# A change to a kernel

A Trainium2 kernel in raw Bass. Each change is traced through the code before it is run; then its result is given, and at the end why.

## The inputs

From the reference program:

~~~python
kernel_name = 'mk_adj_resnorm_d1_adj_r2_a04717'
_drawn_inputs = setup_inputs
def setup_inputs(seed: int=0):
    np.random.seed(seed)
    _w = jnp.asarray
    def _rec_inputs():
        import jax
        import jax.numpy as jnp
        _gk = jax.random.key(seed)
        x = -0.0005207 + 1.001 * jax.random.normal(jax.random.fold_in(_gk, 1), (8192, 128), jnp.float32)
        _w = (1.0 + jnp.arange(8192, dtype=jnp.float32)) ** (-0.5)
        _w = _w / _w.mean()
        _pij = jnp.clip(0.000244141 * _w[:, None] * _w[None, :], 0.0, 1.0)
        _a = jax.random.uniform(jax.random.fold_in(_gk, 2), (8192, 8192)) < _pij
        _a = jnp.logical_or(_a, jnp.eye(8192, dtype=bool))
        _af = _a.astype(jnp.float32)
        _af = _af * jax.random.uniform(jax.random.fold_in(_gk, 3), (8192, 8192), jnp.float32, 0.05, 1)
        adj = _af
        return (x, adj)
    x, adj = _rec_inputs()
    def _L0_gnn_setup():
        import jax, jax.numpy as jnp
        import numpy as np
        N, DIM = (8192, 128)
        def _gru_cell(x, h, W_ih, W_hh, b_ih, b_hh):
            gi = x @ W_ih.T + b_ih
            gh = h @ W_hh.T + b_hh
            i_r, i_z, i_n = jnp.split(gi, 3, axis=-1)
            h_r, h_z, h_n = jnp.split(gh, 3, axis=-1)
            r = jax.nn.sigmoid(i_r + h_r)
            z = jax.nn.sigmoid(i_z + h_z)
            n = jnp.tanh(i_n + r * h_n)
            return (1.0 - z) * n + z * h
        key = jax.random.key(seed)
        ks = jax.random.split(key, 8)
        states = jax.random.normal(ks[0], (N, DIM), dtype=jnp.float32)
        adj = jax.random.uniform(ks[1], (N, N), dtype=jnp.float32)
        s = 1.0 / np.sqrt(DIM)
        W_msg = jax.random.uniform(ks[2], (DIM, DIM), minval=-s, maxval=s, dtype=jnp.float32)
        b_msg = jax.random.uniform(ks[3], (DIM,), minval=-s, maxval=s, dtype=jnp.float32)
        W_ih = jax.random.uniform(ks[4], (3 * DIM, DIM), minval=-s, maxval=s, dtype=jnp.float32)
        W_hh = jax.random.uniform(ks[5], (3 * DIM, DIM), minval=-s, maxval=s, dtype=jnp.float32)
        b_ih = jax.random.uniform(ks[6], (3 * DIM,), minval=-s, maxval=s, dtype=jnp.float32)
        b_hh = jax.random.uniform(ks[7], (3 * DIM,), minval=-s, maxval=s, dtype=jnp.float32)
        return {'states': states, 'adj': adj, 'W_msg': W_msg, 'b_msg': b_msg, 'W_ih': W_ih, 'W_hh': W_hh, 'b_ih': b_ih, 'b_hh': b_hh}
    _L0_gnn_all = _L0_gnn_setup()
    _L0_gnn_in = {k: v for k, v in _L0_gnn_all.items() if k in ('W_msg', 'b_msg', 'W_ih', 'W_hh', 'b_ih', 'b_hh')}
    del _L0_gnn_all
    return {'x': x, 'adj': adj, 'L0_gnn_W_msg': _L0_gnn_in['W_msg'], 'L0_gnn_b_msg': _L0_gnn_in['b_msg'], 'L0_gnn_W_ih': _L0_gnn_in['W_ih'], 'L0_gnn_W_hh': _L0_gnn_in['W_hh'], 'L0_gnn_b_ih': _L0_gnn_in['b_ih'], 'L0_gnn_b_hh': _L0_gnn_in['b_hh']}
def setup_inputs(seed=0):
    import zlib
    import numpy as np
    out = dict(_drawn_inputs(seed))
    spreads = {}
    factors = {'L0_gnn_b_msg': 8.0, 'L0_gnn_b_ih': 3.106, 'L0_gnn_b_hh': 4.993}
    for name, (base, spread) in spreads.items():
        noise = np.random.default_rng([zlib.crc32(name.encode()), seed]).standard_normal(out[name].shape)
        drawn = base * np.exp(spread * noise) if base else spread * noise
        out[name] = jnp.asarray(drawn.astype(out[name].dtype))
    for name, factor in factors.items():
        out[name] = (out[name] * factor).astype(out[name].dtype)
    return out
~~~

## The kernel

This version passes the check below. Parts that the changes do not touch are left out, as marked.

~~~python
import concourse.bass as bass
from concourse import mybir
from contextlib import ExitStack
def gated_graph_layer(nc, x, adj, w_msg, b_msg, w_ih, w_hh, b_ih, b_hh, out):
    fp32 = mybir.dt.float32
    f32r = mybir.dt.float32r
    ALU = mybir.AluOpType
    ACT = mybir.ActivationFunctionType
    LANES = 32
    P = 128
    QUADS = P // LANES
    N, D = x.shape
    SPAN = N // QUADS
    BLOCKS = SPAN // LANES
    PER = 4
    SPLIT = PER - 1
    TILES = BLOCKS // PER
    ROWS = PER * P
    GROUPS = ROWS // LANES
    CHUNKS = 4
    QUARTERS = 4
    PIECES = BLOCKS // PER
    PIECES_CHUNK = PIECES // CHUNKS
    COLS = PIECES_CHUNK * PER * LANES
    RAW = 2
    RING = 4
# ... lines 27 to 33 stand in the diff
    WIDTH = ROWS // HALVES
    KEEP_MSG = 6
    KEEP_SUM = 8
    VE_QUADS = (0, 1)
    ACT_QUADS = (2, 3)
# ... lines 39 to 43 left out
    out_v = out.rearrange("(t p h) d -> t p h d", h=QUADS, t=TILES)
    def chunk_count(t, q):
        return CHUNK_INC * (CHUNKS // RAW * t + q // RAW + (1 if q % RAW else 0))
    def end_quad(h):
        return end_rows[h // 2][:, h * D:(h + 1) * D]
    def part(c):
# ... lines 50 to 59 stand in the diff
        return (SPLIT, SPLIT - 1, SPLIT, 2)[s % PER]
    def vector_blocks(s):
        return range(pool_blocks(s), split_blocks(s))
    def ve_lows(s):
        return sum(len(vector_blocks(k)) for k in range(s)) if s >= 0 else ve_lows(s + PIECES) - VE_TILE
    VE_TILE = sum(len(vector_blocks(k)) for k in range(PIECES))
    ctx = ExitStack()
    with ctx:
        def sb(name, shape, dt=fp32):
            return ctx.enter_context(nc.sbuf_tensor(name, shape, dt))
        def bank(name):
            return ctx.enter_context(nc.psum_tensor(name, [P, ROWS], fp32))
        def sem(name):
            return ctx.enter_context(nc.semaphore(name))
        raw = sb("raw", [P, RAW, GROUPS, COLS])
        turned = sb("turned", [P, RING, PER, ROWS])
        highs = [sb(f"high{k}", [P, split_blocks(PER - HALVES + k) * ROWS], f32r) for k in range(HALVES)]
        lows_of = [sb(f"low{k}", [P, split_blocks(PER - HALVES + k) * ROWS], f32r) for k in range(HALVES)]
        x_high = sb("x_high", [P, TILES, SPLIT * D], f32r)
        x_low = sb("x_low", [P, TILES, SPLIT * D], f32r)
        x_whole = sb("x_whole", [P, QUARTERS, SPLIT, D])
        x_high_last = sb("x_high_last", [P, QUARTERS, D], f32r)
# ... lines 82 to 88 stand in the diff
        state_high = sb("state_high", [P, ROWS], f32r)
        state_low = sb("state_low", [P, ROWS], f32r)
        msg_high, msg_low = state_high, state_low
        end_high, end_low = highs[0][:, 0:ROWS], lows_of[0][:, 0:ROWS]
        end_r, end_n, end_z = (turned[:, 0, k, :] for k in range(3))
# ... lines 94 to 96 left out
        rstd = sb("rstd", [P, QUADS])
        var_eps = sb("var_eps", [P, QUADS])
        four_eps = sb("four_eps", [P, QUADS])
        zero = sb("zero", [P, QUADS])
        waited = sb("waited", [P, 1])
# ... lines 102 to 116 stand in the diff
        ps_r = bank("ps_r")
# ... lines 118 to 136 stand in the diff
        high_copied = sem("high_copied")
        ve_low_done = sem("ve_low_done")
        high_used = sem("high_used")
        piece_used = sem("piece_used")
        ident_done = sem("ident_done")
        consts_done = sem("consts_done")
        w_turned = sem("w_turned")
        w_done = sem("w_done")
# ... lines 145 to 156 stand in the diff
        r_mm = sem("r_mm")
        z_mm = sem("z_mm")
        n_mm = sem("n_mm")
# ... lines 160 to 176 left out
        normed = sem("normed")
        normed_ve = sem("normed_ve")
        stored = sem("stored")
        block = ctx.enter_context(nc.Block())
        @block.sync
        def _(sp):
            def load_x(q):
                for h in SP_BANDS:
                    sp.dma_start(x_stage[LANES * h:LANES * (h + 1), x_blocks(q), :],
                                 x_v[h, :, x_blocks(q), :]).then_inc(x_in[q], 16)
            def load_half(k):
                cols = slice(k * HALF, (k + 1) * HALF)
# ... lines 189 to 199 stand in the diff
                    sp.dma_start(raw[LANES * h:LANES * (h + 1), slot, :, :],
                                 adj_v[h, t, :, :, q * COLS:(q + 1) * COLS]).then_inc(raw_in[slot], 16)
            def next_chunk(t, q):
                sp.wait_ge(piece_turned, PIECES * t + PIECES_CHUNK * (q - RAW + 1))
                load_chunk(t, q)
            def load_rows(t):
                if not isinstance(t, int) or t:
                    sp.wait_ge(state_turned, t)
                sp.dma_start(rows[:, :, :], rows_v[t]).then_inc(rows_in, 16)
# ... lines 209 to 232 stand in the diff
                next_chunk(1, q)
                if q == 0:
                    load_rows(1)
            with sp.Fori(2, TILES) as t:
                for q in range(CHUNKS):
                    if q == 2:
                        store(t - 2)
                    next_chunk(t, q)
# ... lines 241 to 265 stand in the diff
                    if k % (PIECES_CHUNK // HALVES) == 0:
# ... lines 267 to 274 stand in the diff
                    if vector_blocks(s - RING):
                        ve.wait_ge(ve_low_done, VE_TILE * t + ve_lows(s - RING + 1))
                src = raw[:, q % RAW, :, k * PER * LANES:(k + 1) * PER * LANES]
                dst = turned[:, s % RING, :, :].rearrange("p b (g c) -> p g b c", c=LANES)
                nc.vector.transpose(dst, src).then_inc(piece_turned, 1)
            def subtract_low(t, s, b, first):
                done = VE_TILE * t + ve_lows(s) + b - pool_blocks(s)
                ve.wait_ge(high_copied, done + 1)
                if not first or s >= HALVES:
                    ve.wait_ge(piece_used, PIECES * t + s - HALVES + 1)
                nc.vector.tensor_tensor(lows_of[s % HALVES][:, b * ROWS:(b + 1) * ROWS], turned[:, s % RING, b, :],
                                        ps_high[:, :], ALU.subtract).then_inc(ve_low_done, 1)
            def lows(t, s, first):
                for back in range(LAG, LAG + 2):
# ... lines 289 to 292 left out
                    for b in vector_blocks(piece):
                        if b - pool_blocks(piece) == back - LAG:
                            subtract_low(tile, piece, b, first and k >= 0)
            def early(t, s):
                if s == 15:
                    ve.wait_ge(state_high_done, t + 1)
# ... lines 299 to 305 stand in the diff
                if s == 9:
                    ve.wait_ge(r_done, u + 1)
                    if not isinstance(u, int) or u:
                        ve.wait_ge(stored, 16 * u)
                    nc.vector.scalar_tensor_tensor(mixed, ps_r[:, :], 1.0, half_hn,
                                                   ALU.add, ALU.mult).then_inc(gated, 1)
                if s == 10:
                    ve.wait_ge(gated, u + 1)
                    ve.wait_ge(n_mm, u + 1)
                    nc.vector.tensor_tensor(mixed, ps_n[:, :], mixed, ALU.add).then_inc(cand_in, 1)
                if s == 11:
                    ve.wait_ge(z_done, u + 1)
                    nc.vector.scalar_tensor_tensor(ps_h[:, :], tanh_z, 3.0, ps_h[:, :],
                                                   ALU.add, ALU.mult).then_inc(state_scaled, 1)
                    ve.wait_ge(cand_done, u + 1)
                    nc.vector.scalar_tensor_tensor(mixed, tanh_z, 1.0, ps_n[:, :],
                                                   ALU.subtract, ALU.mult).then_inc(cand_scaled, 1)
                    ve.wait_ge(state_scaled, u + 1)
                    ve.wait_ge(cand_scaled, u + 1)
                    nc.vector.tensor_tensor(mixed, ps_h[:, :], mixed, ALU.subtract).then_inc(total_done, 1)
                if s == 14:
                    ve.wait_ge(sum_turned, u + 1)
                    for h in range(QUADS):
                        nc.vector.bn_stats(stats[:, h, :], ps_m[:, h * D:(h + 1) * D]).then_inc(stats_done, 1)
                    ve.wait_ge(stats_done, QUADS * (u + 1))
                    nc.vector.tensor_copy(waited[:, :], zero[:, 0:1])
# ... lines 332 to 340 stand in the diff
                    ve.wait_ge(msg_high_done, TILES + c)
                    nc.vector.tensor_tensor(end_low[:, part(c)], agg[:, part(c)], end_high[:, part(c)].bitcast(fp32),
                                            ALU.subtract).then_inc(msg_done, 1)
                ve.wait_ge(stored, 16 * LAST)
                ve.wait_ge(hn_done, TILES)
                for c in range(HALVES):
                    ve.wait_ge(r_done, TILES + c)
                    nc.vector.scalar_tensor_tensor(mixed[:, part(c)], end_r[:, part(c)], 1.0, half_hn[:, part(c)],
                                                   ALU.add, ALU.mult).then_inc(gated, 1)
                for c in range(HALVES):
                    ve.wait_ge(n_mm, TILES)
                    ve.wait_ge(gated, TILES + c)
                    nc.vector.tensor_tensor(mixed[:, part(c)], ps_n[:, part(c)], mixed[:, part(c)],
                                            ALU.add).then_inc(cand_in, 1)
# ... lines 355 to 362 left out
                for c in range(HALVES):
                    ve.wait_ge(state_scaled, TILES + c)
                    ve.wait_ge(cand_scaled, TILES + c)
                    nc.vector.tensor_tensor(mixed[:, part(c)], ps_h[:, part(c)], mixed[:, part(c)],
                                            ALU.subtract).then_inc(total_done, 1)
# ... lines 368 to 371 left out
                ve.wait_ge(stats_done, QUADS * TILES)
                nc.vector.tensor_copy(waited[:, :], zero[:, 0:1])
                for h in range(QUADS):
                    nc.vector.bn_aggr(moments[:, h, :], stats[:, h, :]).then_inc(moments_done, 1)
                ve.wait_ge(moments_done, QUADS * TILES)
                ve.wait_ge(rstd_done, TILES)
                for h in VE_QUADS:
# ... lines 379 to 405 stand in the diff
                    turn(t, s, False)
                    lows(t, s, False)
                    gru(t - 1, s)
                    early(t, s)
            for s in range(PIECES - LAG, PIECES):
# ... lines 411 to 414 left out
        def _(act):
            def load_x(q):
                for h in ACT_BANDS:
                    act.dma_start(x_stage[LANES * h:LANES * (h + 1), x_blocks(q), :],
                                  x_v[h, :, x_blocks(q), :]).then_inc(x_in[q], 16)
            def load_half(k):
                cols = slice(k * HALF, (k + 1) * HALF)
# ... lines 422 to 432 stand in the diff
                    act.dma_start(raw[LANES * h:LANES * (h + 1), slot, :, :],
                                  adj_v[h, t, :, :, q * COLS:(q + 1) * COLS]).then_inc(raw_in[slot], 16)
            def next_chunk(t, s, last):
                q, k = divmod(s, PIECES_CHUNK)
                if k == PIECES_CHUNK - 1:
                    act.wait_ge(piece_turned, PIECES * t + s + 1)
# ... lines 439 to 442 left out
            def round_high(t, s, first):
                act.wait_ge(piece_turned, PIECES * t + s + 1)
                if not first or s >= HALVES:
                    act.wait_ge(high_used, PIECES * t + s - HALVES + 1)
# ... lines 447 to 453 left out
            def copy_high(t, s, b, first):
# ... lines 455 to 458 left out
                nc.scalar.activation(ps_high[:, :], highs[s % HALVES][:, b * ROWS:(b + 1) * ROWS].bitcast(fp32),
                                     ACT.Copy).then_inc(high_copied, 1)
            def copy_highs(t, s, first):
                for back in range(2):
# ... lines 463 to 466 left out
                    for b in vector_blocks(piece):
                        if b - pool_blocks(piece) == back:
                            copy_high(tile, piece, b, first and k >= 0)
            def early(t, s):
                if s == 13:
                    act.wait_ge(state_turned, t + 1)
# ... lines 473 to 488 stand in the diff
                    act.wait_ge(r_mm, u + 1)
                    nc.scalar.activation(ps_r[:, :], ps_r[:, :], ACT.Tanh, bias=half_bias[:, 0:1],
                                         scale=0.5).then_inc(r_done, 1)
                if s == 9:
                    act.wait_ge(z_mm, u + 1)
                    act.wait_ge(gated, u + 1)
                    nc.scalar.activation(tanh_z, ps_z[:, :], ACT.Tanh, bias=half_bias[:, 1:2],
                                         scale=0.5).then_inc(z_done, 1)
                    act.wait_ge(cand_in, u + 1)
                    nc.scalar.activation(ps_n[:, :], mixed, ACT.Tanh,
                                         bias=bias[:, B_IN:B_IN + 1]).then_inc(cand_done, 1)
                if s == 15:
                    act.wait_ge(shift_done, u + 1)
                    for h in range(QUADS):
# ... lines 503 to 518 stand in the diff
                    nc.scalar.activation(end_r[:, part(c)], ps_r[:, part(c)], ACT.Tanh, bias=half_bias[:, 0:1],
                                         scale=0.5).then_inc(r_done, 1)
                act.wait_ge(z_mm, TILES)
                for c in range(HALVES):
                    nc.scalar.activation(end_z[:, part(c)], ps_z[:, part(c)], ACT.Tanh, bias=half_bias[:, 1:2],
                                         scale=0.5).then_inc(z_done, 1)
                for c in range(HALVES):
                    act.wait_ge(cand_in, TILES + c)
                    nc.scalar.activation(end_n[:, part(c)], mixed[:, part(c)], ACT.Tanh,
                                         bias=bias[:, B_IN:B_IN + 1]).then_inc(cand_done, 1)
                act.wait_ge(shift_done, TILES)
# ... lines 530 to 565 stand in the diff
                    for s in range(PIECES):
                        next_chunk(t, s, False)
# ... lines 568 to 580 left out
        def _(pool):
            nc.gpsimd.memset(ident[:, :], 0.0).then_inc(ident_done, 1)
            pool.wait_ge(ident_done, 1)
            nc.gpsimd.affine_select(out=ident[:, :], in_=ident[:, :], compare_op=ALU.not_equal, fill=1.0, base=0,
                                    pattern=[[-1, P]], channel_multiplier=1).then_inc(ident_done, 1)
            def subtract_low(t, s, first):
                pool.wait_ge(high_done, PIECES * t + s + 1)
                if not first or s >= HALVES:
                    pool.wait_ge(piece_used, PIECES * t + s - HALVES + 1)
                n = pool_blocks(s) * ROWS
                nc.gpsimd.tensor_tensor(lows_of[s % HALVES][:, 0:n],
# ... lines 592 to 605 stand in the diff
                    nc.gpsimd.tensor_tensor(var_eps[:, :], moments[:, :, 1], four_eps[:, :],
                                            ALU.add).then_inc(var_done, 1)
                    nc.gpsimd.tensor_tensor(minus_mean[:, :], zero[:, :], moments[:, :, 0],
                                            ALU.subtract).then_inc(mean_done, 1)
# ... lines 610 to 614 left out
                    nc.gpsimd.tensor_tensor(shift[:, :], minus_mean[:, :], rstd[:, :],
                                            ALU.mult).then_inc(shift_done, 1)
            def last_norm():
                pool.wait_ge(moments_done, QUADS * TILES)
                nc.gpsimd.tensor_tensor(var_eps[:, :], moments[:, :, 1], four_eps[:, :],
                                        ALU.add).then_inc(var_done, 1)
# ... lines 621 to 623 left out
                nc.gpsimd.tensor_tensor(minus_mean[:, :], zero[:, :], moments[:, :, 0],
                                        ALU.subtract).then_inc(mean_done, 1)
                pool.wait_ge(rstd_done, TILES)
# ... lines 627 to 635 stand in the diff
            with pool.Fori(1, TILES) as t:
                for s in range(PIECES):
# ... lines 638 to 641 left out
        def _(pe):
            def x_block(blocks, last, s, b):
                return last[:, s // PER, :] if b == SPLIT else blocks[:, s, b * D:(b + 1) * D]
# ... lines 645 to 659 stand in the diff
                    nc.tensor.matmul(ps[:, :], x_whole[:, s // PER, s % PER, :], turned[:, s % RING, SPLIT, :],
                                     start=start, stop=False)
                pe.wait_ge(high_done, PIECES * t + s + 1)
                for b in range(split_blocks(s)):
                    rhs = highs[s % HALVES][:, b * ROWS:(b + 1) * ROWS]
                    nc.tensor.matmul(ps[:, :], x_block(x_low, x_low_last, s, b), rhs, start=False, stop=False)
                    last = nc.tensor.matmul(ps[:, :], x_block(x_high, x_high_last, s, b), rhs, start=False, stop=False)
                last.then_inc(high_used, 1)
            def low_products(t, s, odd):
                ps = sums[odd]
                stop = s == PIECES - 1
                n = split_blocks(s)
                pe.wait_ge(low_done, PIECES * t + s + 1)
                for b in range(n):
                    if b in vector_blocks(s):
                        pe.wait_ge(ve_low_done, VE_TILE * t + ve_lows(s) + b - pool_blocks(s) + 1)
                    last = nc.tensor.matmul(ps[:, :], x_block(x_high, x_high_last, s, b),
# ... lines 677 to 683 left out
            def early(t, s):
                if s == 10:
# ... lines 686 to 689 left out
                    for h in range(QUADS):
                        cols = ps_h[:, :].rearrange("d (p h) -> d h p", h=QUADS)[:, h, :]
                        last = nc.tensor.transpose(cols, rows[:, h, :], ident[:, :])
                    last.then_inc(state_turned, 1)
# ... lines 694 to 698 left out
                if s == 15:
                    if not isinstance(t, int) or t:
                        pe.wait_ge(z_done, t)
                    in_halves(ps_z, W_HZ, state_high, state_low, True, False)
            def gru(u, s):
                if s == 0:
# ... lines 705 to 715 stand in the diff
                if s == 6:
                    in_halves(ps_z, W_IZ, msg_high, msg_low, False, True).then_inc(z_mm, 1)
                    pe.wait_ge(hn_done, u + 1)
# ... lines 719 to 724 stand in the diff
                    last.then_inc(sum_turned, 1)
            def keep_busy(n):
# ... lines 727 to 737 stand in the diff
                keep_busy(KEEP_MSG)
                pe.wait_ge(msg_done, TILES + 1)
                in_halves(ps_r, W_IR, end_high, end_low, False, True).then_inc(r_mm, 1)
                in_halves(ps_z, W_IZ, end_high, end_low, False, True).then_inc(z_mm, 1)
                pe.wait_ge(hn_done, TILES)
                in_halves(ps_n, W_IN, end_high, end_low, True, True).then_inc(n_mm, 1)
                keep_busy(KEEP_SUM)
                pe.wait_ge(total_done, TILES + 1)
                for h in range(QUADS):
                    cols = mixed.rearrange("d (p h) -> d h p", h=QUADS)[:, h, :]
# ... lines 748 to 771 stand in the diff
                    products(t, s, odd, False)
                    low_products(t - 1, PIECES - 1, 1 - odd) if s == 0 else low_products(t, s - 1, odd)
# ... lines 774 to 797 left out
~~~

## The check

Each version is built for the chip and then run in the instruction-level simulator with its race detector on. The run must end, and the outputs must be finite and agree with the reference within bounds. A version can fail by a data race, a semaphore race, a deadlock, NaN or inf, wrong values, a read of memory that it has not written, or a refusal by the build. The simulator fills memory that was never written with NaN and refuses most reads of bytes that still belong to an earlier tile.

## Change 1, to the kernel above

~~~diff
--- before.py
+++ after.py
@@ -27,7 +27,7 @@
     HALVES = 2
     CHUNK_INC = 16 * QUADS
     HALF = COLS // 2
-    WARM_UP = 10
+    FOLD_BANKS = 3
     EPS = 1e-5
     LAG = 2
     LAST = TILES - 1
@@ -50,10 +50,6 @@
         return slice(c * WIDTH, (c + 1) * WIDTH)
     def x_blocks(q):
         return slice(q * BLOCKS // QUARTERS, (q + 1) * BLOCKS // QUARTERS)
-    def x_tiles(q):
-        return slice(q * TILES // QUARTERS, (q + 1) * TILES // QUARTERS)
-    def low_by_vector(q):
-        return q % 2 == 1
     def split_blocks(s):
         return PER if s % PER == PER - 1 else SPLIT
     def pool_blocks(s):
@@ -82,7 +78,6 @@
         x_low_last = sb("x_low_last", [P, QUARTERS, D], f32r)
         work = sb("work", [P, 3, ROWS])
         x_stage = raw[:, RAW // 2:, :, :].rearrange("p s g c -> p (s g c)").rearrange("p (b d) -> p b d", d=D)
-        x_split = x_stage.rearrange("p (t b) d -> p t (b d)", b=PER)
         agg, mixed, half_hn = (work[:, k, :] for k in range(3))
         tanh_z = half_hn
         y = mixed.rearrange("p (h d) -> p h d", d=D)
@@ -102,15 +97,15 @@
         minus_mean = sb("minus_mean", [P, QUADS])
         shift = sb("shift", [P, QUADS])
         minus_half = sb("minus_half", [P, QUADS])
-        staged = turned[:, RING - 1, :, :].rearrange("p b (k d) -> p (b k) d", d=D)
-        w_rows = staged[:, 0:7, :]
-        bias_rows = staged[0:7, 7, :]
+        w_rows = work.rearrange("p a (k d) -> p (a k) d", d=D)
+        bias_rows = w_rows[0:7, 7, :]
         w_msg_t = sb("w_msg_t", [P, D])
         w_high = sb("w_high", [P, 6, D], f32r)
         w_low = sb("w_low", [P, 6, D], f32r)
         ident = sb("ident", [P, P])
         bias = sb("bias", [P, 7])
-        half_bias = sb("half_bias", [P, 3])
+        half_each = sb("half_each", [P, 7])
+        half_bias = sb("half_bias", [P, 2])
         sums = (bank("ps_even"), bank("ps_odd"))
         ps_m = bank("ps_m")
         ps_h = bank("ps_h")
@@ -118,19 +113,23 @@
         ps_z = bank("ps_z")
         ps_n = bank("ps_n")
         ps_high = bank("ps_high")
-        end_msg = (ps_m, ps_high)
+        turned_banks = (ps_r, ps_z)
+        fold_banks = (ps_n, ps_h, ps_m)
         end_rows = (ps_m, ps_z)
-        W_IR, W_IZ, W_IN, W_HR, W_HZ, W_HN = range(6)
+        W_IR, W_IZ, W_IN, W_HR, W_HZ, W_HN, W_MSG = range(7)
         B_MSG, B_IR, B_IZ, B_IN, B_HR, B_HZ, B_HN = range(7)
         raw_in = [sem(f"raw_in{k}") for k in range(RAW)]
         x_in = [sem(f"x_in{k}") for k in range(QUARTERS)]
         w_in = sem("w_in")
-        x_whole_done = sem("x_whole_done")
+        w_msg_in = sem("w_msg_in")
+        w_msg_turned = sem("w_msg_turned")
+        w_msg_done = sem("w_msg_done")
+        x_turned = sem("x_turned")
+        xt_done = sem("xt_done")
+        x_folded = sem("x_folded")
         x_high_done = sem("x_high_done")
-        x_low_done_ve = sem("x_low_done_ve")
-        x_low_done_pool = sem("x_low_done_pool")
+        x_done = sem("x_done")
         half_in = [sem(f"half_in{k}") for k in range(HALVES)]
-        warmed = sem("warmed")
         piece_turned = sem("piece_turned")
         high_done = sem("high_done")
         low_done = sem("low_done")
@@ -145,12 +144,10 @@
         w_high_done = sem("w_high_done")
         w_low_done = sem("w_low_done")
         bias_done = sem("bias_done")
-        agg_done = sem("agg_done")
         rows_in = sem("rows_in")
         state_turned = sem("state_turned")
         state_high_done = sem("state_high_done")
         state_done = sem("state_done")
-        msg_mm = sem("msg_mm")
         relu_done = sem("relu_done")
         msg_high_done = sem("msg_high_done")
         msg_done = sem("msg_done")
@@ -189,11 +186,8 @@
                 for h in SP_BANDS:
                     sp.dma_start(raw[LANES * h:LANES * (h + 1), 0, :, cols],
                                  adj_v[h, 0, :, :, cols]).then_inc(half_in[k], 16)
-            def await_split():
-                sp.wait_ge(x_whole_done, QUARTERS)
-                sp.wait_ge(x_high_done, 2 * QUARTERS)
-                sp.wait_ge(x_low_done_ve, QUARTERS)
-                sp.wait_ge(x_low_done_pool, QUARTERS)
+            def await_turned():
+                sp.wait_ge(x_turned, PIECES)
             def load_chunk(t, q):
                 slot = q % RAW
                 for h in SP_BANDS:
@@ -209,24 +203,20 @@
             def store(u):
                 sp.wait_ge(normed, QUADS * (u + 1))
                 sp.dma_start(out_v[u], y).then_inc(stored, 16)
-            def store_quads():
-                for k in range(len(VE_QUADS)):
-                    sp.wait_ge(normed_ve, k + 1)
-                    sp.dma_start(out_v[LAST, :, VE_QUADS[k]], y[:, VE_QUADS[k], :]).then_inc(stored, 16)
-                    sp.wait_ge(normed, QUADS * LAST + k + 1)
-                    sp.dma_start(out_v[LAST, :, ACT_QUADS[k]], y[:, ACT_QUADS[k], :]).then_inc(stored, 16)
-            load_x(0)
-            load_x(1)
-            sp.dma_start(w_rows[:, 0, :], w_msg).then_inc(w_in, 16)
-            sp.dma_start(w_rows[:, 1:4, :], w_ih.rearrange("(k e) d -> e k d", e=P)).then_inc(w_in, 16)
-            sp.dma_start(bias_rows[1:4, :], b_ih.rearrange("(k e) -> k e", e=P)).then_inc(w_in, 16)
-            load_x(2)
-            load_x(3)
+            def store_pair():
+                sp.wait_ge(normed_ve, len(VE_QUADS))
+                sp.dma_start(out_v[LAST, :, VE_QUADS[0]:VE_QUADS[-1] + 1],
+                             y[:, VE_QUADS[0]:VE_QUADS[-1] + 1, :]).then_inc(stored, 16)
+            sp.dma_start(w_rows[:, W_MSG, :], w_msg).then_inc(w_msg_in, 16)
+            for q in range(QUARTERS):
+                load_x(q)
             load_half(0)
             load_half(1)
-            await_split()
+            await_turned()
             load_chunk(0, 1)
             load_rows(0)
+            sp.dma_start(w_rows[:, 0:3, :], w_ih.rearrange("(k e) d -> e k d", e=P)).then_inc(w_in, 16)
+            sp.dma_start(bias_rows[1:4, :], b_ih.rearrange("(k e) -> k e", e=P)).then_inc(w_in, 16)
             for q in range(RAW, CHUNKS):
                 next_chunk(0, q)
             for q in range(CHUNKS):
@@ -241,25 +231,20 @@
                     if q == 0:
                         load_rows(t)
             store(TILES - 2)
-            store_quads()
-            sp.wait_ge(stored, 16 * (TILES - 1 + QUADS))
+            store_pair()
+            sp.wait_ge(stored, 16 * (TILES - 1 + 2))
         @block.vector
         def _(ve):
-            def split_x(q):
-                ve.wait_ge(x_in[q], 16 * QUADS)
-                nc.vector.tensor_copy(x_high[:, x_tiles(q), :],
-                                      x_split[:, x_tiles(q), 0:SPLIT * D]).then_inc(x_high_done, 1)
-                last = (q + 1) * PER - 1
-                nc.vector.tensor_copy(x_high_last[:, q, :], x_split[:, last, SPLIT * D:]).then_inc(x_high_done, 1)
-                nc.vector.tensor_copy(x_whole[:, q, :, :],
-                                      x_split[:, last - SPLIT:last, SPLIT * D:]).then_inc(x_whole_done, 1)
-                if low_by_vector(q):
-                    ve.wait_ge(x_high_done, 2 * (q + 1))
-                    nc.vector.tensor_tensor(x_low_last[:, q, :], x_split[:, last, SPLIT * D:],
-                                            x_high_last[:, q, :].bitcast(fp32), ALU.subtract).then_inc(x_low_done_ve, 1)
-                    nc.vector.tensor_tensor(x_low[:, x_tiles(q), :], x_split[:, x_tiles(q), 0:SPLIT * D],
-                                            x_high[:, x_tiles(q), :].bitcast(fp32),
-                                            ALU.subtract).then_inc(x_low_done_ve, 1)
+            def split_low(s):
+                ps = fold_banks[s % FOLD_BANKS]
+                q, k = divmod(s, PER)
+                ve.wait_ge(x_high_done, s + 1)
+                nc.vector.tensor_tensor(x_low[:, s, :], ps[:, 0:SPLIT * D], x_high[:, s, :].bitcast(fp32), ALU.subtract)
+                if k == PER - 1:
+                    nc.vector.tensor_tensor(x_low_last[:, q, :], ps[:, SPLIT * D:], x_high_last[:, q, :].bitcast(fp32),
+                                            ALU.subtract).then_inc(x_done, 1)
+                else:
+                    nc.vector.tensor_copy(x_whole[:, q, k, :], ps[:, SPLIT * D:]).then_inc(x_done, 1)
             def turn(t, s, first):
                 q, k = divmod(s, PIECES_CHUNK)
                 if first and q == 0:
@@ -267,8 +252,8 @@
                         ve.wait_ge(half_in[k // (PIECES_CHUNK // HALVES)], CHUNK_INC)
                 elif k == 0:
                     ve.wait_ge(raw_in[q % RAW], chunk_count(t, q))
-                if first and s == RING - 1:
-                    ve.wait_ge(warmed, 1)
+                if first and s < RING:
+                    ve.wait_ge(x_folded, PER * (s + 1))
                 if not first or s >= RING:
                     ve.wait_ge(high_used, PIECES * t + s - RING + 1)
                     ve.wait_ge(low_done, PIECES * t + s - RING + 1)
@@ -299,7 +284,7 @@
                     nc.vector.tensor_tensor(state_low[:, :], ps_h[:, :], state_high[:, :].bitcast(fp32),
                                             ALU.subtract).then_inc(state_done, 1)
             def gru(u, s):
-                if s == 6:
+                if s == 5:
                     ve.wait_ge(msg_high_done, u + 1)
                     nc.vector.tensor_tensor(msg_low[:, :], ps_m[:, :], msg_high[:, :].bitcast(fp32),
                                             ALU.subtract).then_inc(msg_done, 1)
@@ -332,9 +317,9 @@
                     for h in range(QUADS):
                         nc.vector.bn_aggr(moments[:, h, :], stats[:, h, :]).then_inc(moments_done, 1)
             def last_gru():
-                for c in range(HALVES):
-                    ve.wait_ge(msg_mm, TILES + c)
-                    nc.vector.tensor_scalar(agg[:, part(c)], end_msg[c][:, part(c)], bias[:, B_MSG:B_MSG + 1], 0.0,
+                ve.wait_ge(piece_used, PIECES * TILES)
+                for c in range(HALVES):
+                    nc.vector.tensor_scalar(agg[:, part(c)], sums[1][:, part(c)], bias[:, B_MSG:B_MSG + 1], 0.0,
                                             ALU.add, ALU.max).then_inc(relu_done, 1)
                 for c in range(HALVES):
                     ve.wait_ge(relu_done, TILES + c)
@@ -379,27 +364,32 @@
                     nc.vector.tensor_scalar(y[:, h, :], end_quad(h), moments[:, h, 0:1], rstd[:, h:h + 1],
                                             ALU.subtract, ALU.mult).then_inc(normed_ve, 1)
             def prepare_weights():
+                ve.wait_ge(w_high_done, 2)
                 ve.wait_ge(w_done, 2)
-                nc.vector.tensor_tensor(half_bias[:, 0:2], bias[:, B_IR:B_IR + 2], bias[:, B_HR:B_HR + 2],
-                                        ALU.add).then_inc(bias_done, 1)
-                nc.vector.tensor_copy(half_bias[:, 2:3], bias[:, B_HN:B_HN + 1]).then_inc(bias_done, 1)
-                ve.wait_ge(w_high_done, 2)
-                nc.vector.tensor_tensor(w_low[:, 0:3, :], ps_h[:, D:4 * D].rearrange("p (k d) -> p k d", d=D),
+                nc.vector.tensor_tensor(w_low[:, 0:3, :], ps_h[:, 0:3 * D].rearrange("p (k d) -> p k d", d=D),
                                         w_high[:, 0:3, :].bitcast(fp32), ALU.subtract).then_inc(w_low_done, 1)
                 nc.vector.tensor_tensor(w_low[:, 3:6, :], ps_m[:, 0:3 * D].rearrange("p (k d) -> p k d", d=D),
                                         w_high[:, 3:6, :].bitcast(fp32), ALU.subtract).then_inc(w_low_done, 1)
-                ve.wait_ge(bias_done, 2)
-                nc.vector.tensor_scalar(half_bias[:, :], half_bias[:, :], 0.5, None,
-                                        ALU.mult).then_inc(bias_done, 1)
+                nc.vector.scalar_tensor_tensor(half_bias[:, :], ps_m[:, 3 * D + B_IR:3 * D + B_IR + 2], 0.5,
+                                               half_each[:, B_HR:B_HR + 2], ALU.mult, ALU.add).then_inc(bias_done, 1)
             nc.vector.memset(zero[:, :], 0.0).then_inc(consts_done, 1)
             nc.vector.memset(four_eps[:, :], 4 * EPS).then_inc(consts_done, 1)
             nc.vector.memset(minus_half[:, :], -0.5).then_inc(consts_done, 1)
-            for q in range(QUARTERS):
-                split_x(q)
-            prepare_weights()
+            for s in range(2 * PER):
+                split_low(s)
             for s in range(PIECES):
                 turn(0, s, True)
                 lows(0, s, True)
+                if s == 1:
+                    for k in range(8, 11):
+                        split_low(k)
+                if s == 2:
+                    for k in range(11, 15):
+                        split_low(k)
+                if s == 3:
+                    split_low(15)
+                if s == 10:
+                    prepare_weights()
                 early(0, s)
             with ve.Fori(1, TILES) as t:
                 for s in range(PIECES):
@@ -422,11 +412,28 @@
                 for h in ACT_BANDS:
                     act.dma_start(raw[LANES * h:LANES * (h + 1), 0, :, cols],
                                   adj_v[h, 0, :, :, cols]).then_inc(half_in[k], 16)
-            def await_split():
-                act.wait_ge(x_whole_done, QUARTERS)
-                act.wait_ge(x_high_done, 2 * QUARTERS)
-                act.wait_ge(x_low_done_ve, QUARTERS)
-                act.wait_ge(x_low_done_pool, QUARTERS)
+            def copy_turned(q):
+                for k in range(PER):
+                    s = q * PER + k
+                    act.wait_ge(x_turned, s + 1)
+                    nc.scalar.activation(turned[:, q, k, :], turned_banks[s % 2][:, :], ACT.Copy).then_inc(xt_done, 1)
+            def split_high(q):
+                for k in range(PER):
+                    s = q * PER + k
+                    ps = fold_banks[s % FOLD_BANKS]
+                    act.wait_ge(x_folded, s + 1)
+                    if k == PER - 1:
+                        nc.scalar.activation(x_high_last[:, q, :], ps[:, SPLIT * D:], ACT.Copy)
+                    nc.scalar.activation(x_high[:, s, :], ps[:, 0:SPLIT * D], ACT.Copy).then_inc(x_high_done, 1)
+            def prepare_weights():
+                act.wait_ge(w_turned, 1)
+                nc.scalar.activation(w_high[:, 0:3, :].rearrange("p k d -> p (k d)"), ps_h[:, 0:3 * D],
+                                     ACT.Copy).then_inc(w_high_done, 1)
+                nc.scalar.activation(w_high[:, 3:6, :].rearrange("p k d -> p (k d)"), ps_m[:, 0:3 * D],
+                                     ACT.Copy).then_inc(w_high_done, 1)
+                nc.scalar.activation(bias[:, :], ps_m[:, 3 * D:3 * D + 7], ACT.Copy).then_inc(w_done, 1)
+                nc.scalar.activation(half_each[:, :], ps_m[:, 3 * D:3 * D + 7], ACT.Copy,
+                                     scale=0.5).then_inc(w_done, 1)
             def load_chunk(t, q):
                 slot = q % RAW
                 for h in ACT_BANDS:
@@ -473,16 +480,17 @@
                     nc.scalar.activation(state_high[:, :], ps_h[:, :], ACT.Copy).then_inc(state_high_done, 1)
             def gru(u, s, odd):
                 if s == 2:
-                    copy_agg(u, odd)
+                    act.wait_ge(piece_used, PIECES * (u + 1))
+                    if not isinstance(u, int) or u:
+                        act.wait_ge(normed, QUADS * u)
+                    nc.scalar.activation(ps_m[:, :], sums[odd][:, :], ACT.Relu,
+                                         bias=bias[:, B_MSG:B_MSG + 1]).then_inc(relu_done, 1)
                     act.wait_ge(hn_mm, u + 1)
                     if not isinstance(u, int) or u:
                         act.wait_ge(cand_scaled, u)
-                    nc.scalar.activation(half_hn, ps_n[:, :], ACT.Identity, bias=half_bias[:, 2:3],
+                    nc.scalar.activation(half_hn, ps_n[:, :], ACT.Identity, bias=half_each[:, B_HN:B_HN + 1],
                                          scale=0.5).then_inc(hn_done, 1)
-                if s == 4:
-                    act.wait_ge(msg_mm, u + 1)
-                    nc.scalar.activation(ps_m[:, :], ps_m[:, :], ACT.Relu,
-                                         bias=bias[:, B_MSG:B_MSG + 1]).then_inc(relu_done, 1)
+                if s == 3:
                     act.wait_ge(relu_done, u + 1)
                     nc.scalar.activation(msg_high[:, :], ps_m[:, :], ACT.Copy).then_inc(msg_high_done, 1)
                 if s == 7:
@@ -503,16 +511,12 @@
                         nc.scalar.activation(y[:, h, :], ps_m[:, h * D:(h + 1) * D], ACT.Identity,
                                              bias=shift[:, h:h + 1], scale=rstd[:, h:h + 1]).then_inc(normed, 1)
             def last_gru():
-                act.wait_ge(piece_used, PIECES * TILES)
-                act.wait_ge(msg_mm, LAST)
-                for c in range(HALVES):
-                    nc.scalar.activation(agg[:, part(c)], sums[1][:, part(c)], ACT.Copy).then_inc(agg_done, 1)
                 for c in range(HALVES):
                     act.wait_ge(relu_done, TILES + c)
                     nc.scalar.activation(end_high[:, part(c)], agg[:, part(c)], ACT.Copy).then_inc(msg_high_done, 1)
                 act.wait_ge(hn_mm, TILES)
                 act.wait_ge(cand_scaled, LAST)
-                nc.scalar.activation(half_hn, ps_n[:, :], ACT.Identity, bias=half_bias[:, 2:3],
+                nc.scalar.activation(half_hn, ps_n[:, :], ACT.Identity, bias=half_each[:, B_HN:B_HN + 1],
                                      scale=0.5).then_inc(hn_done, 1)
                 act.wait_ge(r_mm, TILES)
                 for c in range(HALVES):
@@ -530,36 +534,43 @@
                 for h in ACT_QUADS:
                     nc.scalar.activation(y[:, h, :], end_quad(h), ACT.Identity,
                                          bias=shift[:, h:h + 1], scale=rstd[:, h:h + 1]).then_inc(normed, 1)
-            def copy_agg(u, odd):
-                act.wait_ge(piece_used, PIECES * (u + 1))
-                if not isinstance(u, int) or u:
-                    act.wait_ge(msg_mm, u)
-                nc.scalar.activation(agg, sums[odd][:, :], ACT.Copy).then_inc(agg_done, 1)
+                act.wait_ge(normed, QUADS * LAST + len(ACT_QUADS))
+                act.dma_start(out_v[LAST, :, ACT_QUADS[0]:ACT_QUADS[-1] + 1],
+                              y[:, ACT_QUADS[0]:ACT_QUADS[-1] + 1, :]).then_inc(stored, 16)
             load_x(0)
             load_x(1)
+            act.wait_ge(w_msg_turned, 1)
+            nc.scalar.activation(w_msg_t[:, :], sums[1][:, 0:D], ACT.Copy).then_inc(w_msg_done, 1)
+            act.wait_ge(x_in[0], 16 * QUADS)
+            load_x(2)
+            copy_turned(0)
+            act.wait_ge(x_in[1], 16 * QUADS)
+            load_x(3)
+            split_high(0)
+            copy_turned(1)
+            act.wait_ge(x_in[2], 16 * QUADS)
+            load_half(0)
+            copy_turned(2)
+            split_high(1)
+            act.wait_ge(x_in[3], 16 * QUADS)
+            load_half(1)
+            copy_turned(3)
+            load_chunk(0, 1)
             act.dma_start(bias_rows[0:1, :], b_msg.rearrange("(k e) -> k e", k=1)).then_inc(w_in, 16)
-            act.dma_start(w_rows[:, 4:7, :], w_hh.rearrange("(k e) d -> e k d", e=P)).then_inc(w_in, 16)
+            act.dma_start(w_rows[:, 3:6, :], w_hh.rearrange("(k e) d -> e k d", e=P)).then_inc(w_in, 16)
             act.dma_start(bias_rows[4:7, :], b_hh.rearrange("(k e) -> k e", e=P)).then_inc(w_in, 16)
-            load_x(2)
-            load_x(3)
-            load_half(0)
-            load_half(1)
-            act.wait_ge(w_turned, 1)
-            nc.scalar.activation(w_high[:, 0:3, :].rearrange("p k d -> p (k d)"), ps_h[:, D:4 * D],
-                                 ACT.Copy).then_inc(w_high_done, 1)
-            nc.scalar.activation(w_high[:, 3:6, :].rearrange("p k d -> p (k d)"), ps_m[:, 0:3 * D],
-                                 ACT.Copy).then_inc(w_high_done, 1)
-            nc.scalar.activation(w_msg_t[:, :], ps_h[:, 0:D], ACT.Copy).then_inc(w_done, 1)
-            nc.scalar.activation(bias[:, :], ps_m[:, 3 * D:3 * D + 7], ACT.Copy).then_inc(w_done, 1)
-            await_split()
-            load_chunk(0, 1)
+            split_high(2)
             for s in range(PIECES):
                 next_chunk(0, s, False)
                 round_high(0, s, True)
                 copy_highs(0, s, True)
                 early(0, s)
+                if s == 1:
+                    split_high(3)
+                if s == 6:
+                    prepare_weights()
                 if s == PIECES - 1:
-                    act.wait_ge(bias_done, 3)
+                    act.wait_ge(bias_done, 1)
             with act.Fori(1, TILES - 2, 2) as pair:
                 for odd in (1, 0):
                     t = pair + 1 - odd
@@ -592,14 +603,6 @@
                                         turned[:, s % RING, :, :].rearrange("p b r -> p (b r)")[:, 0:n],
                                         highs[s % HALVES][:, 0:n].bitcast(fp32),
                                         ALU.subtract).then_inc(low_done, 1)
-            def split_low(q):
-                last = (q + 1) * PER - 1
-                pool.wait_ge(x_high_done, 2 * (q + 1))
-                nc.gpsimd.tensor_tensor(x_low_last[:, q, :], x_split[:, last, SPLIT * D:],
-                                        x_high_last[:, q, :].bitcast(fp32), ALU.subtract).then_inc(x_low_done_pool, 1)
-                nc.gpsimd.tensor_tensor(x_low[:, x_tiles(q), :], x_split[:, x_tiles(q), 0:SPLIT * D],
-                                        x_high[:, x_tiles(q), :].bitcast(fp32),
-                                        ALU.subtract).then_inc(x_low_done_pool, 1)
             def gru(u, s):
                 if s == 13:
                     pool.wait_ge(moments_done, QUADS * (u + 1))
@@ -627,9 +630,6 @@
                 pool.wait_ge(mean_done, TILES)
                 nc.gpsimd.tensor_tensor(shift[:, :], minus_mean[:, :], rstd[:, :],
                                         ALU.mult).then_inc(shift_done, 1)
-            for q in range(QUARTERS):
-                if not low_by_vector(q):
-                    split_low(q)
             pool.wait_ge(consts_done, 3)
             for s in range(PIECES):
                 subtract_low(0, s, True)
@@ -645,15 +645,9 @@
             def products(t, s, odd, first):
                 ps = sums[odd]
                 if s == 0 and not first:
-                    pe.wait_ge(agg_done, t - 1)
-                if first and s % QUARTERS == 0:
-                    q = s // QUARTERS
-                    pe.wait_ge(x_whole_done, q + 1)
-                    pe.wait_ge(x_high_done, 2 * (q + 1))
-                    if low_by_vector(q):
-                        pe.wait_ge(x_low_done_ve, 2 * (q // 2 + 1))
-                    else:
-                        pe.wait_ge(x_low_done_pool, 2 * (q // 2 + 1))
+                    pe.wait_ge(relu_done, t - 1)
+                if first:
+                    pe.wait_ge(x_done, s + 1)
                 start = s == 0
                 if split_blocks(s) == SPLIT:
                     pe.wait_ge(piece_turned, PIECES * t + s + 1)
@@ -705,11 +699,6 @@
                     if not isinstance(u, int) or u:
                         pe.wait_ge(cand_scaled, u)
                     in_halves(ps_n, W_HN, state_high, state_low, True, True).then_inc(hn_mm, 1)
-                if s == 2:
-                    pe.wait_ge(agg_done, u + 1)
-                    if not isinstance(u, int) or u:
-                        pe.wait_ge(normed, QUADS * u)
-                    nc.tensor.matmul(ps_m[:, :], w_msg_t[:, :], agg, start=True, stop=True).then_inc(msg_mm, 1)
                 if s == 5:
                     pe.wait_ge(msg_done, u + 1)
                     in_halves(ps_r, W_IR, msg_high, msg_low, False, True).then_inc(r_mm, 1)
@@ -719,6 +708,7 @@
                     in_halves(ps_n, W_IN, msg_high, msg_low, True, True).then_inc(n_mm, 1)
                 if s == 11:
                     pe.wait_ge(total_done, u + 1)
+                    pe.wait_ge(msg_done, u + 1)
                     for h in range(QUADS):
                         cols = mixed.rearrange("d (p h) -> d h p", h=QUADS)[:, h, :]
                         last = nc.tensor.transpose(ps_m[:, h * P:(h + 1) * P], cols, ident[:, :])
@@ -727,11 +717,6 @@
                 for _k in range(n):
                     nc.tensor.matmul(ps_high[:, :], w_high[:, W_HN, :], state_high[:, :], start=True, stop=True)
             def last_gru():
-                pe.wait_ge(normed, QUADS * LAST)
-                for c in range(HALVES):
-                    pe.wait_ge(agg_done, TILES + c)
-                    nc.tensor.matmul(end_msg[c][:, part(c)], w_msg_t[:, :], agg[:, part(c)],
-                                     start=True, stop=True).then_inc(msg_mm, 1)
                 pe.wait_ge(cand_scaled, LAST)
                 in_halves(ps_n, W_HN, state_high, state_low, True, True).then_inc(hn_mm, 1)
                 pe.wait_ge(relu_done, TILES + 1)
@@ -748,24 +733,54 @@
                     last = nc.tensor.transpose(end_quad(h), cols, ident[:, :])
                     if h % 2 == 1:
                         last.then_inc(sum_turned, 1)
+            def turn_x(q):
+                pe.wait_ge(x_in[q], 16 * QUADS)
+                for k in range(PER):
+                    s = q * PER + k
+                    if s >= 2:
+                        pe.wait_ge(xt_done, s - 1)
+                    for b in range(PER):
+                        last = nc.tensor.transpose(turned_banks[s % 2][:, b * P:(b + 1) * P], x_stage[:, s * PER + b, :],
+                                                   ident[:, :])
+                    last.then_inc(x_turned, 1)
+            def fold_x(q):
+                for k in range(PER):
+                    s = q * PER + k
+                    pe.wait_ge(xt_done, s + 1)
+                    if s >= FOLD_BANKS:
+                        pe.wait_ge(x_done, s - FOLD_BANKS + 1)
+                    for b in range(PER):
+                        last = nc.tensor.matmul(fold_banks[s % FOLD_BANKS][:, b * D:(b + 1) * D],
+                                                turned[:, q, k, b * P:(b + 1) * P], w_msg_t[:, :], start=True, stop=True)
+                    last.then_inc(x_folded, 1)
+            def turn_weights():
+                pe.wait_ge(w_in, 16 * 5)
+                pe.wait_ge(x_done, PIECES)
+                for k in range(6):
+                    dst = ps_h[:, k * D:(k + 1) * D] if k < 3 else ps_m[:, (k - 3) * D:(k - 2) * D]
+                    nc.tensor.transpose(dst, w_rows[:, k, :], ident[:, :])
+                nc.tensor.transpose(ps_m[:, 3 * D:3 * D + 7], bias_rows, ident[0:7, 0:7]).then_inc(w_turned, 1)
             pe.wait_ge(ident_done, 2)
-            pe.wait_ge(w_in, 16 * 6)
-            for k in range(7):
-                dst = ps_h[:, k * D:(k + 1) * D] if k < 4 else ps_m[:, (k - 4) * D:(k - 3) * D]
-                last = nc.tensor.transpose(dst, w_rows[:, k, :], ident[:, :])
-            nc.tensor.transpose(ps_m[:, 3 * D:3 * D + 7], bias_rows, ident[0:7, 0:7]).then_inc(w_turned, 1)
-            for _k in range(WARM_UP):
-                last = nc.tensor.matmul(ps_z[:, :], ident[:, :],
-                                        w_rows[:, 0:PER, :].rearrange("p k d -> p (k d)"), start=True, stop=True)
-            last.then_inc(warmed, 1)
+            pe.wait_ge(w_msg_in, 16)
+            nc.tensor.transpose(sums[1][:, 0:D], w_rows[:, W_MSG, :], ident[:, :]).then_inc(w_msg_turned, 1)
+            pe.wait_ge(w_msg_done, 1)
+            turn_x(0)
+            fold_x(0)
+            turn_x(1)
+            turn_x(2)
+            fold_x(1)
+            turn_x(3)
+            fold_x(2)
+            fold_x(3)
             for s in range(PIECES):
                 products(0, s, 0, True)
                 if s:
                     low_products(0, s - 1, 0)
-                if s == 8:
-                    pe.wait_ge(w_done, 2)
-                    pe.wait_ge(w_high_done, 2)
+                if s == 5:
+                    turn_weights()
+                if s == 10:
                     pe.wait_ge(w_low_done, 2)
+                    pe.wait_ge(bias_done, 1)
                 early(0, s)
             def tile(t, odd):
                 for s in range(PIECES):
~~~

### Trace

1. Hunks in order.
- Constants: `WARM_UP` goes, `FOLD_BANKS = 3` comes; `x_tiles`, `low_by_vector` and `x_split` go.
- `w_rows` moves from `turned[3]` to `work` (12 rows of 128); `bias_rows` is row 7, partitions 0-6. `half_each` is new; `half_bias` shrinks to 2 columns.
- PSUM names: `turned_banks` (ps_r, ps_z), `fold_banks` (ps_n, ps_h, ps_m); `end_msg` goes. New semaphores for w_msg, x_turned, xt_done, x_folded and x_done; agg_done, msg_mm and warmed go.
- SP: new load order, `await_turned`, `store_pair`.
- VE: `split_low`, `turn` gated by x_folded, msg_low at s 5, final ReLU straight from `sums[1]`, new `prepare_weights`.
- ACT: `copy_turned`, `split_high`, `prepare_weights`, ReLU from `sums[odd]` into ps_m, last store.
- Pool: its split goes.
- PE: `turn_x`, `fold_x`, `turn_weights`; the message matmul goes.

2. Shapes: SPAN 2048, BLOCKS 64, PIECES 16, TILES 16, COLS 512. One raw slot is 16*512 = 8192 floats = 64 blocks of 128, so `x_stage` is exactly slot 1. `load_half` writes slot 0, hence no clash.

3. Algebra. `sums[1][:, 0:D]` receives W_msg transposed, [in, out]. `turned[:, q, k, ...]` holds x block transposed, [in, node]. A matmul gives lhsT.T @ rhs = x·W^T, [node, out]. The aggregate is then already [out, row], and ReLU with `bias[:, B_MSG:B_MSG + 1]` per partition replaces the removed matmul. Equal by linearity.

4. PSUM turn banks. Transposes of piece s write bank s%2 after `pe.wait_ge(xt_done, s - 1)`, so copies 0..s-2 are done; s=2 needs 1, s=15 needs 14. ACT reads after x_turned s+1. PE and ACT stay on separate banks.

5. Fold banks. Fold s=3 reuses ps_n after x_done 1; s=15 needs 13, i.e. `split_low(12)`. Can ACT and VE read one bank together? asks whether both can read at once; `ve.wait_ge(x_high_done, s + 1)` is met by the last ACT copy of the bank. The first ACT copy at k=3, and the first VE subtract, carry no increment. The Trainium skill's Vector page says the next op does not start until the pipe empties, and both queues are strict FIFO. The following instruction's increment therefore covers the earlier one for another engine. The stale-read warning there concerns a consumer on the same engine without a semaphore; no such consumer follows either write. Four start=True matmuls into disjoint columns only clear bits, and nothing accumulates there.

6. Deadlock in the start-up? PE order: turn 0, fold 0, turn 1, turn 2, fold 1, turn 3, fold 2, fold 3. ACT: copy 0, split 0, copy 1, copy 2, split 1, copy 3, split 2, then the loop, with split 3 at s=1. VE: low 0-7, turn 0, turn 1, low 8-10, turn 2, low 11-14, turn 3, low 15.
- Fold 0, s=3 needs x_done 1: ACT split 0 supplies x_high_done 1 from x_folded 1.
- Copy 1 follows split 0, which needs only x_folded 4. Turn 2 needs xt_done up to 10, met by copies 1 and 2.
- Fold 1, s=7 needs x_done 5: split 1 starts after copy 2, fed by turn 2, earlier on PE.
- Turn 3 needs xt_done 14; copy 3 follows split 1, which needs x_folded 8, done.
- Fold 2, s=11 needs x_done 9 = `split_low(8)`, after VE turns 0 and 1, which need x_folded 4 and 8. x_high_done 9 needs x_folded 9, whose fold needs x_done 6.
- `turn(0, 2)` needs x_folded 12, hence x_done 9: already there.
- Fold 14 needs x_done 12 = `split_low(11)`; fold 15 needs 13 = `split_low(12)`; ACT is in split 3, reached after piece_turned 2.
- `turn(0, 3)` needs x_folded 16, hence x_done 13, issued at VE s=2. Then `subtract_low(0, 1, 2)` needs high_copied 1, made at ACT s=1 before split 3.

No cycle arises.

7. Does `turn` overwrite unread x^T? Slot s<4 waits `PER * (s + 1)` folds, all of quarter s. Closed. Raw slot 1: SP waits x_turned 16; ACT's last `copy_turned(3)` waited the same before `load_chunk(0, 1)`.

8. Weights. w_in: two DMAs on SP, three on ACT, `16 * 5` agrees, so the full count means all landed. Rows 0-2 are w_ih, 3-5 w_hh, matching W_IR..W_HN. Row 6 was read early by PE and is not rewritten before `mixed` at tile 1. `turn_weights` overwrites ps_h and ps_m after x_done 16. ACT reads both on w_turned; VE reads ps_m only after w_high_done 2 and w_done 2. PE s=10 waits w_low_done 2 and bias_done 1 before early(10) reuses ps_h. ACT stalls at s=6 for w_turned; PE at s=5 needs high_done 6, already issued. VE prepares after turn(0,10); PE's wait follows products(0,10). No cycle.

9. Bias arithmetic: `half_bias` = 0.5·b_i + half_each of b_h, one PSUM input only. `half_each[:, B_HN]` is 0.5·b_hn, as the old third column. Copy with scale 0.5 is within out = func(scale*in + bias). ACT waits bias_done 1 before its main loop, which orders its own bias and half_each writes too.

10. Steady loop. ACT s=2 writes ps_m after piece_used 16(u+1) and normed 4u. Previous ps_m readers were VE bn_stats and ACT's own normalisation, both before normed. At u=0 they were ACT's and VE's weight reads, before bias_done. `msg_high` aliases `state_high`: is it still being read by PE? ACT's hn_mm wait at s=2, after W_HN, the last state product, precedes s=3. VE's msg_low goes through msg_high_done. PE s=11 overwrites ps_m after the added `pe.wait_ge(msg_done, u + 1)`.

11. `sums` reuse: tile t s=0 waits relu_done t-1, which is the ReLU of tile t-2, the same bank. ACT at s=2 needs PE's low_products(t-1,15) at PE s=0, whose last vector block needs ACT s=0 and VE s=2; VE's turn needs high_used 16t-1. No cycle.

12. End. relu_done is 15 from ACT, then VE adds 16 and 17; VE's adds follow msg_high_done 15, so the two engines' increments are ordered. VE waits piece_used 256, so `end_high`, which aliases `highs[0]`, is free. The removed `normed` wait on PE: final writes to ps_m come after total_done 17, and VE had waited `stored, 16 * LAST`, which follows normed 60. keep_busy writes ps_high after relu_done 17, later than VE's last read.

13. Final stores: normed_ve 2 on SP, normed 62 on ACT, disjoint quads; 15 + 2 stores make 272, as waited.

14. The omitted loop lines, such as ACT 568-580 and PE 774-797, are unchanged; nothing printed contradicts them. SBUF grows by only a few words per partition, and the banks stay at eight.

15. Weighing: no fault found. The riskiest new access is x_low, written without its own increment and read by PE; the following instruction's `x_done` and FIFO order close it. The forecast is a pass, with small doubt over that and over Copy's scale.

Verdict before the run: it passes the check (chance of passing: 86 in 100).

### Result

The version passed the check. It also gave the right result on a Trainium2 chip.

## Why change 1 passed

A near version failed with a data race:

~~~text
PsumBankConflict: PSUM bank conflict (core 0): Activation WRITE(ps_high) and the earlier PE WRITE(ps_high) both use PSUM bank 7, partitions 0-31, and nothing orders them: the earlier instruction is PE instruction #121 and engine Activation is only synchronized with PE instructions through #113.
Prior Instruction I-1792 :  PE Matmult out=[dt.float32@ps_high_set+384:[[512, 128], [1, 128]]] in=[dt.float32@w_msg_t_set:[[128, 128], [1, 128]], dt.float32@turned_set+7040:[[8192, 128], [1, 128]]] start_tensor_calc=True stop_tensor_calc=True tile_size=(128, 128) tile_position=(0, 0)  update:S[x_folded]++1
[cut]
~~~

From that version to this one:

~~~diff
--- before.py
+++ after.py
@@ -115,5 +115,5 @@
         ps_high = bank("ps_high")
         turned_banks = (ps_r, ps_z)
-        fold_banks = (ps_n, ps_high, ps_m)
+        fold_banks = (ps_n, ps_h, ps_m)
         end_rows = (ps_m, ps_z)
         W_IR, W_IZ, W_IN, W_HR, W_HZ, W_HN, W_MSG = range(7)
~~~

The easiest place to break is the choice of banks for the folded x, because PE is still folding when the main loop has begun on ACT. ACT runs `copy_highs(0, 1, True)`, which writes `ps_high`, before `split_high(3)`. By then its newest wait on folds is the last one in `split_high(2)`, `x_folded` 12.

The near version had `fold_banks = (ps_n, ps_high, ps_m)`. Its message names a PE matmul reading `turned` at 7040 = 3*2048 + 512 + 384: q 3, k 1, b 3, the last matmul of fold 13, and 13 % 3 = 1 selects `ps_high`. Each fold is four matmuls, so #113 fits the end of fold 11 and #121 the end of fold 13. The only printed ACT write to `ps_high` is the one in `copy_high`.

This version has `fold_banks = (ps_n, ps_h, ps_m)`. ACT then touches a fold bank only after `act.wait_ge(x_folded, s + 1)`. The next writer of `ps_h` is PE itself in `turn_weights`, after `pe.wait_ge(x_done, PIECES)`.

The rule that two engines must be ordered on one bank and quadrant comes from the message and the Trainium skill's PSUM page, which reports wrong data on silicon. The near version on a chip: not run.

The trace in hindsight. No step's conclusion proved false. Step 5 gives too strong a ground, though: the page it cites speaks of VE, not ACT, calls the gap no data-visibility fence, and adds that a next op which is not held starts earlier. Steps 5, 6 and 8 decide the case: fold counts, `x_high_done` and `x_done` waits, and `ps_h` and `ps_m` rewritten "after x_done 16". The recounts hold, such as x_done 13 for fold 15, normed 62 and 272 at the end.

A gap remains: no step asks whether another ACT write, `copy_high`, shares a fold bank while PE still folds, which is what the near version got wrong. Step 15 names `x_low` as riskiest instead; the result settles that doubt for this program, on simulator and chip.

Step 6 leans on left-out lines of `copy_high`, `copy_highs` and `lows`; step 14 says so only of other loop lines.

To carry over. When a start-up phase borrows PSUM banks that the main loop also uses, list for each borrowed bank every engine's first main-loop access and find the wait that puts it after the other engines' last start-up accesses, reads included, since one engine may enter the loop while another is still in start-up.
